# A change to a kernel

A Trainium2 kernel in raw Bass. Each change is traced through the code before it is run; then its result is given, and at the end why.

## The inputs

From the reference program:

~~~python
kernel_name = 'mk_cond_seq_d1_seqx_r8_fb9be7'
~~~

The reference program's inputs, by name, type and shape:

~~~text
x: float32 [32, 128, 144]
cond_1152: float32 [32, 144]
L0_cond_Wq: float32 [144, 144]
L0_cond_Wk: float32 [144, 144]
L0_cond_Wv: float32 [144, 144]
L0_cond_Wp: float32 [144, 144]
L0_cond_bp: float32 [144]
L0_cond_W1: float32 [144, 576]
L0_cond_b1: float32 [576]
L0_cond_W2: float32 [576, 144]
L0_cond_b2: float32 [144]
L0_cond_Wa: float32 [144, 864]
L0_cond_ba: float32 [864]
~~~

## The kernel

This version passes the check below. Parts that the changes do not touch are left out, as marked.

~~~python
from contextlib import ExitStack
import numpy as np
import concourse.bass as bass
from concourse import mybir
F32 = mybir.dt.float32
F32R = mybir.dt.float32r
BF16 = mybir.dt.bfloat16
ALU = mybir.AluOpType
ACT = mybir.ActivationFunctionType
AX = mybir.AxisListType
NB, T, D = 32, 128, 144
H = 16
HD = D // H
# ... lines 14 to 16 left out
KA = 128
KB = D - KA
HH = H // 2
FC = (FF + 127) // 128
FL = FF - (FC - 1) * 128
MASKED = -3.0e38
# ... lines 23 to 28 stand in the diff
    mod_dram = nc.dram_tensor("modulation", [NB, 6 * D], F32, kind="Internal").ap()
    ctx = ExitStack()
    with ctx:
        def sb(name, shape, dt=F32):
            return ctx.enter_context(nc.sbuf_tensor(name, shape, dt))
        def sem(name):
            return ctx.enter_context(nc.semaphore(name))
        def view(t, offset, dims, parts=128):
            width = int(np.prod(t.shape[1:]))
            return bass.AP(t, offset, [[width, parts], *dims])
        def slot_pair(p, q, k):
            offset, step = slots(q, k)
            return view(stack[p], offset, [[step, 2], [HS, H], [1, HD]])
# ... lines 42 to 48 stand in the diff
        w1_tail = sb("w1_tail", [3 * KB, FF])
# ... lines 50 to 55 left out
        wp_a = sb("wp_a", [128, D])
        wp_b = sb("wp_b", [KB + 1, D])
# ... lines 58 to 78 left out
        bcg = [sb(f"bcg{p}", [128, D]) for p in range(2)]
# ... lines 80 to 82 left out
        y3 = [sb(f"y3{p}", [128, YW], F32R) for p in range(2)]
# ... lines 84 to 94 stand in the diff
        ctxn = sb("ctxn", [128, D + 1])
        backT = sb("backT", [128, 2, 128])
        gated = sb("gated", [128, D])
        hT = [sb(f"hT{p}", [128, FC, 256]) for p in range(2)]
        gated2 = [sb(f"gated2{t}", [128, D]) for t in range(2)]
        bank = [ctx.enter_context(nc.psum_tensor(f"bank{i}", [128, 512], F32)) for i in range(8)]
        B_XT, B_QKV, B_QKT, B_CTX = 0, 1, 2, 7
# ... lines 102 to 108 stand in the diff
            "identities consts vconsts cond_act cond_T condT_ev mod_mm mod_ev weights w1_high w1_split "
# ... lines 110 to 132 stand in the diff
        block = ctx.enter_context(nc.Block())
        @block.sync
        def _(sp):
# ... lines 136 to 140 left out
            sp.dma_start(wa_a[:, :], Wa[0:KA, :]).then_inc(s["wa_in"], 16)
            sp.dma_start(wa_b[0:KB, :], Wa[KA:D, :]).then_inc(s["wa_in"], 16)
            sp.dma_start(wa_b[KB:KB + 1, :], ba.unsqueeze(0)).then_inc(s["wa_in"], 16)
# ... lines 144 to 146 left out
            for n, w in enumerate((Wq, Wk, Wv)):
                sp.dma_start(wqkv[:, n * D:(n + 1) * D], w[0:KA, :]).then_inc(s["wqkv_in"], 16)
# ... lines 149 to 152 left out
            sp.dma_start(wp_a[:, :], Wp[0:KA, :]).then_inc(s["wp_in"], 16)
            sp.dma_start(wp_b[0:KB, :], Wp[KA:D, :]).then_inc(s["wp_in"], 16)
            sp.dma_start(wp_b[KB:KB + 1, :], bp.unsqueeze(0)).then_inc(s["wp_in"], 16)
            sp.wait_ge(s["mod_out0"], 16)
# ... lines 157 to 174 stand in the diff
            load_x(3)
            sp.dma_start(w1[:, :], W1[0:KA, :]).then_inc(s["w1_in"], 16)
            sp.dma_start(w1_tail[:, :], thrice(W1, FF)).then_inc(s["w1_in"], 16)
            sp.dma_start(w2[:, 0:FC - 1, :], W2[0:(FC - 1) * 128, :].rearrange("(c p) d -> p c d", p=128))\
                .then_inc(s["w2_in"], 16)
            sp.dma_start(w2[0:FL, FC - 1, :], W2[(FC - 1) * 128:FF, :]).then_inc(s["w2_in"], 16)
            sp.dma_start(w2[FL:FL + 1, FC - 1, :], b2.unsqueeze(0)).then_inc(s["w2_in"], 16)
            with nc.allow_non_contiguous_dma(reason="the bias of the hidden layer, one element a partition"):
# ... lines 183 to 188 stand in the diff
            def load2(j, t):
                b = 2 * j + t
                if due(b - 1):
                    sp.wait_ge(s["ym2_ready"], b - 1)
                sp.dma_start(bcm[t][:, :], row(b, 3 * D, 2 * D)).then_inc(s[f"bc2_in{t}"], 16)
            def gate2(j, t):
# ... lines 195 to 197 left out
                sp.dma_start(bcg[t][:, :], row(b, 5 * D, D)).then_inc(s[f"bcg_in{t}"], 16)
            sp.wait_ge(s["mod_out1"], 16)
            sp.wait_ge(s["ym_ready"], NB)
# ... lines 201 to 223 left out
            sp.wait_ge(s["out_done"], 16 * NPAIR)
        @block.gpsimd
        def _(pool):
            g = nc.gpsimd
            g.memset(identf[:, :], 0.0)
            g.memset(identb[:, :], 0.0).then_inc(s["identities"], 1)
            pool.wait_ge(s["identities"], 1)
            for m in (identf, identb):
                last = g.affine_select(out=m[:, :], in_=m[:, :], compare_op=ALU.not_equal, fill=1.0, base=0,
# ... lines 233 to 254 stand in the diff
                pool.wait_ge(s[arrived], count)
                pool.wait_ge(s[ready], b + 1)
                g.tensor_tensor(ts[p][:, :], tn[p][:, :], bcm[p][:, D:2 * D], ALU.mult).then_inc(s[scaled], 1)
                pool.wait_ge(s[scaled], b + 1)
                g.tensor_tensor(ym[p][:, :], ts[p][:, :], bcm[p][:, 0:D], ALU.add).then_inc(s[ym_ready], 1)
                pool.wait_ge(s[ym_ready], b + 1)
                if due(used_count):
                    pool.wait_ge(s[used], used_count)
                standing()
                g.tensor_scalar(y3[p][:, 0:D], ym[p][:, :], 1.0, 0.0, ALU.mult, ALU.add).then_inc(s[yhi], 1)
                g.tensor_scalar(y3[p][:, Y_HI_B:Y_HI_B + KB], ym[p][:, KA:D], 1.0, 0.0, ALU.mult, ALU.add)
                pool.wait_ge(s[yhi], b + 1)
                g.tensor_tensor(y3[p][:, Y_LO_B:Y_LO_B + KB], ym[p][:, KA:D], y3[p][:, KA:D].bitcast(F32),
# ... lines 268 to 279 stand in the diff
                mid = slot_pair(p, 2, 2)
                g.tensor_scalar(mid, r, 1.0, 0.0, ALU.mult, ALU.add).then_inc(s["mid_ready"], 1)
# ... lines 282 to 289 stand in the diff
                                base=0, pattern=[[0, HH], [1, 128]], channel_multiplier=-1)\
                    .then_inc(s["p_ready"], 1)
            def split_w1():
# ... lines 293 to 300 left out
                g.tensor_tensor(w1_rest[2 * KB:3 * KB, :], w1_tail[2 * KB:3 * KB, :],
                                w1_rest[2 * KB:3 * KB, :].bitcast(F32), ALU.subtract)\
                    .then_inc(s["w1_split"], 1)
                pool.wait_ge(s["w1_split"], 1)
# ... lines 305 to 329 stand in the diff
        def _(act):
# ... lines 331 to 339 left out
            a.copy(condT[0:KB + 1, 1, :], bank[0][0:KB + 1, NB:2 * NB]).then_inc(s["condT_ev"], 1)
            deviation(1, 0, XG)
            for n in range(2):
                dst = mod[:, n * 3 * D:(n + 1) * 3 * D].rearrange("p (n d) -> p n d", n=3)
                src = bank[1 + n][0:NB, 0:3 * D].rearrange("p (n d) -> p n d", n=3)
# ... lines 345 to 375 stand in the diff
                        act.wait_ge(s["pv_done"], 2 * b + h - 1)
# ... lines 377 to 417 stand in the diff
                    n = 128 if c < FC - 1 else FL
                    act.wait_ge(s["w1_done"], FC * j + c + 1)
                    if c == 0:
                        if due(2 * j - 2):
                            act.wait_ge(s["w2_done"], 2 * j - 2)
# ... lines 423 to 431 stand in the diff
            with act.Fori(1, NPAIR // 2) as k:
# ... lines 433 to 435 left out
        def _(dve):
            v = nc.vector
            v.memset(cond_silu[:, D:D + 1], 1.0)
# ... lines 439 to 445 stand in the diff
                for b in range(n * XG, (n + 1) * XG):
                    last = v.bn_stats(st1[:, b, :], xr[:, b, :])
                last.then_inc(s["stats"], 1)
# ... lines 449 to 460 left out
            def inverse_deviation(times, lo, hi):
                g = slice(lo, hi)
                base = 4 * (times - 1)
# ... lines 464 to 469 left out
                dve.wait_ge(s["nchain"], base + 3)
                v.reciprocal(rstd[:, g], rsd[:, g]).then_inc(s["nchain"], 1)
                dve.wait_ge(s["nchain"], base + 4)
                v.tensor_scalar(rstd[:, g], rstd[:, g], 2.0, None, ALU.mult).then_inc(s["norm_ready"], 1)
                dve.wait_ge(s["norm_ready"], 2 * times - 1)
                v.scalar_tensor_tensor(out=nmr[:, g], in0=mean_sum[:, g], scalar=-0.5, in1=rstd[:, g],
                                       op0=ALU.mult, op1=ALU.mult).then_inc(s["norm_ready"], 1)
                dve.wait_ge(s["norm_ready"], 2 * times)
            def normalize(b, p, name, used):
                if due(b - 1):
                    dve.wait_ge(s[used], b - 1)
# ... lines 481 to 488 stand in the diff
                hi = slot_pair(p, 0, 0)
# ... lines 490 to 545 stand in the diff
            dve.wait_ge(s["stats"], 1)
# ... lines 547 to 555 left out
            v.tensor_tensor(wqkv_rest[2 * KB:3 * KB, :], wqkv_tail[2 * KB:3 * KB, :],
                            wqkv_rest[2 * KB:3 * KB, :].bitcast(F32), ALU.subtract).then_inc(s["weights"], 1)
# ... lines 558 to 571 left out
            def evacuate_y2(j, q):
                for t in range(2):
                    b = 2 * j + t
                    dve.wait_ge(s["xT2_done"], b + 1)
                    if t == 0:
                        if due(FC * j - FC):
                            dve.wait_ge(s["w1_done"], FC * j - FC)
                    v.tensor_copy(yT[q][:, 0:2, t * 128:(t + 1) * 128],
# ... lines 580 to 618 stand in the diff
                for t in range(2):
                    b = 2 * j + t
                    dve.wait_ge(s["w2_done"], b + 1)
                    dve.wait_ge(s[f"bcg_in{t}"], 16 * (NPAIR + 1) + 16 * j)
# ... lines 623 to 646 left out
        def _(pe):
            mmul = nc.tensor.matmul
            tr = nc.tensor.transpose
# ... lines 650 to 653 left out
            tr(bank[0][0:KB + 1, NB:2 * NB], cond_silu[:, KA:D + 1], identf[0:NB, 0:NB]).then_inc(s["cond_T"], 1)
            pe.wait_ge(s["condT_ev"], 1)
            pe.wait_ge(s["wa_in"], 48)
            for n in range(2):
                cols = slice(n * 3 * D, (n + 1) * 3 * D)
                mmul(bank[1 + n][0:NB, 0:3 * D], condT[:, 0, :], wa_a[:, cols], start=True, stop=False)
                mmul(bank[1 + n][0:NB, 0:3 * D], condT[0:KB + 1, 1, :], wa_b[:, cols],
                     start=False, stop=True).then_inc(s["mod_mm"], 1)
            def transpose_y(dst, src):
# ... lines 663 to 674 stand in the diff
                dst = bank[B_QKV][:, 0:3 * D]
                mmul(dst, yT[p][:, 0, 0:128], wqkv_hi[:, :], start=True, stop=False)
                mmul(dst, yT[p][:, 0, 0:128], wqkv_lo[:, :], start=False, stop=False)
# ... lines 678 to 685 stand in the diff
                    if due(b):
                        pe.wait_ge(s["kTev"], b)
                else:
                    pe.wait_ge(s["qTev"], b + 1)
                dst = bank[B_QKT][:, :].bitcast(BF16)
                for j in range(HH):
# ... lines 692 to 702 stand in the diff
                    last_max = 4 * b + 2 * h + n - 1
                    if due(last_max):
                        pe.wait_ge(s["max_done"], last_max)
                    mmul(bank[k][:, :].rearrange("p (h t) -> p h t", t=128), identb[:, :],
                         mask[:, :].unsqueeze(1).to_broadcast([128, HH // 2, 128]),
# ... lines 708 to 773 stand in the diff
            front_x(0, 1)
            pe.wait_ge(s["weights"], 2)
            pe.wait_ge(s["mod_ev"], 4)
# ... lines 777 to 811 stand in the diff
                    if due(b - 1):
                        pe.wait_ge(s["yT2_ready"], b - 1)
                    transpose_y(bank[t], y3[t]).then_inc(s["xT2_done"], 1)
            def expand(j, q, chunks):
                pe.wait_ge(s["yT2_ready"], 2 * j + 2)
                for c in chunks:
                    n = 128 if c < FC - 1 else FL
                    f = slice(c * 128, c * 128 + n)
                    dst = bank[H_BANK[c]][0:n, 0:256]
                    before = FC * j + c - 2 if c >= 3 else FC * (j - 1) + (FC - 1, FC, 3)[c]
                    if due(before):
                        pe.wait_ge(s["silu_done"], before)
                    mmul(dst, w1_hi[:, f], yT[q][:, 0, :], start=True, stop=False)
                    mmul(dst, w1_hi[:, f], yT[q][:, 1, :], start=False, stop=False)
                    mmul(dst, w1_lo[:, f], yT[q][:, 0, :], start=False, stop=False)
                    mmul(dst, w1_rest[:, f], yT[q][0:3 * KB, 2, :], start=False, stop=True)\
                        .then_inc(s["w1_done"], 1)
            def contract(j, q):
                for t in range(2):
# ... lines 831 to 833 left out
                    for c in range(FC):
# ... lines 835 to 837 left out
                        last = mmul(bank[5 + t][:, 0:D], hT[q][0:n, c, t * 128:(t + 1) * 128], w2[0:n, c, :],
                                    start=(c == 0), stop=(c == FC - 1))
                    last.then_inc(s["w2_done"], 1)
            def pair(j, q, front):
                expand(j, q, range(FC))
                if front:
# ... lines 844 to 864 stand in the diff
                pair(2 * k + 1, 1, True)
# ... lines 866 to 884 left out
~~~

## The check

Each version is built for the chip and then run in the instruction-level simulator with its race detector on. The run must end, and the outputs must be finite and agree with the reference within bounds. A version can fail by a data race, a semaphore race, a deadlock, NaN or inf, wrong values, a read of memory that it has not written, or a refusal by the build. The simulator fills memory that was never written with NaN and refuses most reads of bytes that still belong to an earlier tile.

## Change 1, to the kernel above

~~~diff
--- before.py
+++ after.py
@@ -23,6 +23,7 @@
 Y_LO_B, Y_HI_B, Y_LO_A = D, D + KB, D + 2 * KB
 YW = D + 2 * KB + KA
 HS = 64
+M_ROW = 6 * HD
 def slots(q, k):
     return q * HD, H * HS + (k - q) * HD
 def build(nc, x, cond, Wq, Wk, Wv, Wp, bp, W1, b1, W2, b2, Wa, ba, out):
@@ -42,7 +43,6 @@
         identf = sb("identf", [128, 128])
         identb = sb("identb", [128, 128], BF16)
         mask = sb("mask", [128, 128], BF16)
-        pick = sb("pick", [128, HH, 128], BF16)
         wqkv = sb("wqkv", [128, 3 * D])
         wqkv_tail = sb("wqkv_tail", [3 * KB, 3 * D])
         w1 = sb("w1", [128, FF])
@@ -84,11 +84,11 @@
         yT = [sb(f"yT{p}", [128, 3, 256], F32R) for p in range(2)]
         stack = [sb(f"stack{p}", [128, 2 * H * HS], BF16) for p in range(2)]
         resid = [sb(f"resid{p}", [128, 2 * D]) for p in range(2)]
-        vx = [sb(f"vx{p}", [128, H, HD + 1]) for p in range(2)]
-        qkT = [sb(f"qkT{p}", [128, 2, HH, 128], BF16) for p in range(2)]
+        vx = [sb(f"vx{u}", [128, H, HD + 1]) for u in range(4)]
+        qkT = [sb(f"qkT{u}", [128, 2, HH, 128], BF16) for u in range(4)]
         mx = sb("mx", [128, 2, HH])
-        mm = [sb(f"mm{h}", [128, 128], BF16) for h in range(2)]
-        mT = [sb(f"mT{h}", [128, 128], BF16) for h in range(2)]
+        mm = [sb(f"mm{h}", [128, 2, 2, HH // 2], BF16) for h in range(2)]
+        mT = [sb(f"mT{h}", [2 * HH, 128], BF16) for h in range(2)]
         P = [sb(f"P{h}", [128, HH, 128]) for h in range(2)]
         ctxT = sb("ctxT", [128, 4, 128])
         rden = sb("rden", [128, H])
@@ -102,7 +102,7 @@
         S_BANK = (3, 4)
         ST_BANK = (5, 6)
         H_BANK = (2, 3, 4, 2, 3)
-        m_slot = (bank[B_XT][:, 384:448].bitcast(BF16), bank[B_QKV][:, 448:512].bitcast(BF16))
+        m_slot = (bank[B_XT][0:2 * HH, 384:448].bitcast(BF16), bank[B_QKV][0:2 * HH, 448:512].bitcast(BF16))
         s = {n: sem(n) for n in (
             "x_in0 x_in1 x_in2 x_in3 cond_in wa_in wqkv_in w1_in wp_in w2_in b1_in "
             "mod_out0 mod_out1 bcm_in0 bcm_in1 bcg_in0 bcg_in1 out_done "
@@ -110,23 +110,23 @@
             "stats moments ve_ready sd_ready nchain norm_ready "
             "t_ready scaled ym_ready yhi_ready y_ready xT_done yT_ready qkv_done qk_high v_ready resid_ready "
             "mid_ready stack_ready dup_ready qT_done kT_done qTev kTev "
-            "s_done max_done mhi mm_ready mT_done mT_ev st_done exp_done p_ready pv_done "
+            "s_done max_done mhi mm_ready mT_done mT_ev m_placed0 m_placed1 st_done exp_done p_ready pv_done "
             "ctxT_ev tok_done rden_ready ctxn_ready back_done back_ev wp_done gated_read x1_ready stats2 "
             "bc2_in0 bc2_in1 t2_ready scaled2 ym2_ready yhi2_ready y2_ready xT2_done yT2_ready w1_done silu_done w2_done "
             "gated2_ready result_ready").split()}
         def due(count):
             return not (isinstance(count, int) and count <= 0)
-        def later(i, p, d):
-            return i + (p + d) // 2, (p + d) % 2
+        def later(i, u, d):
+            return i + (u + d) // 4, (u + d) % 4
         def sequences(eng, step):
-            step(0, 0, False, 3)
-            step(0, 1, True, 3)
-            step(1, 0, True, 3)
-            with eng.Fori(1, (NB - 4) // 2) as i:
-                step(i, 1, True, 3)
-                step(i + 1, 0, True, 3)
-            for b in range(NB - 3, NB):
-                step(b // 2, b % 2, True, NB - 1 - b)
+            for b in range(4):
+                step(0, b, min(b, 2), 3)
+            with eng.Fori(1, NB // 4 - 1) as i:
+                for u in range(4):
+                    step(i, u, 2, 3)
+            for b in range(NB - 4, NB + 1):
+                step(b // 4, b % 4, 2, NB - 1 - b)
+        LAST = (NB // 4 - 1, 3)
         XG = NB // 4
         NEARLY = NB - 4
         NPAIR = NB // 2
@@ -157,18 +157,33 @@
             def row(b, lo, n):
                 return mod_dram[bass.ds(b, 1), lo:lo + n].to_broadcast([128, n]) if not isinstance(b, int) \
                     else mod_dram[b:b + 1, lo:lo + n].to_broadcast([128, n])
-            def load_modulation(i, p):
-                b = 2 * i + p
+            def load_modulation(i, u):
+                b, p = 4 * i + u, u % 2
                 if due(b - 1):
                     sp.wait_ge(s["ym_ready"], b - 1)
                 sp.dma_start(bcm[p][:, :], row(b, 0, 2 * D)).then_inc(s[f"bcm_in{p}"], 16)
-            def step(i, p, tail, more):
-                b = 2 * i + p
-                if more >= 2:
-                    load_modulation(*later(i, p, 2))
+            def load_gate(i, u):
+                b, p = 4 * i + u, u % 2
                 if due(b - 1):
                     sp.wait_ge(s["gated_read"], b - 1)
                 sp.dma_start(bcg[p][:, :], row(b, 2 * D, D)).then_inc(s[f"bcg_in{p}"], 16)
+            def place_maxima(i, u, h):
+                b = 4 * i + u
+                sp.wait_ge(s["mT_ev"], 2 * b + h + 1)
+                for n in range(2):
+                    for w in range(2):
+                        r = 64 * n + M_ROW + w
+                        c = (2 * n + w) * HH // 2
+                        sp.dma_start(qkT[u][r:r + 1, 0, h * HH // 2:(h + 1) * HH // 2, :],
+                                     mT[h][c:c + HH // 2, :]).then_inc(s[f"m_placed{h}"], 16)
+            def step(i, u, behind, more):
+                if behind >= 1:
+                    load_gate(*later(i, u, -1))
+                if more >= 0:
+                    place_maxima(i, u, 0)
+                    place_maxima(i, u, 1)
+                if more >= 3:
+                    load_modulation(*later(i, u, 3))
             load_modulation(0, 0)
             load_modulation(0, 1)
             load_x(2)
@@ -183,6 +198,7 @@
                 sp.dma_start(b1c[:, 0:FC - 1], b1[0:(FC - 1) * 128].rearrange("(c p) -> p c", p=128))\
                     .then_inc(s["b1_in"], 16)
                 sp.dma_start(b1c[0:FL, FC - 1:FC], b1[(FC - 1) * 128:FF].unsqueeze(1)).then_inc(s["b1_in"], 16)
+            load_modulation(0, 2)
             sp.wait_ge(s["mod_ev"], 4)
             sp.dma_start(mod_dram[:, 3 * D:6 * D], mod[:, 3 * D:6 * D]).then_inc(s["mod_out1"], 16)
             sequences(sp, step)
@@ -233,22 +249,13 @@
                                        pattern=[[-1, 128]], channel_multiplier=1)
             last.then_inc(s["identities"], 1)
             g.memset(mask[:, :], 0.0)
-            g.memset(pick[:, :, :], 0.0)
-            g.memset(mm[0][:, :], 0.0)
-            g.memset(mm[1][:, :], 0.0)
             g.memset(ctxn[:, D:D + 1], 1.0)
-            g.memset(vx[0][:, :, :], 1.0)
-            g.memset(vx[1][:, :, :], 1.0).then_inc(s["consts"], 1)
+            for u in range(4):
+                last = g.memset(vx[u][:, :, :], 1.0)
+            last.then_inc(s["consts"], 1)
             pool.wait_ge(s["consts"], 1)
             g.affine_select(out=mask[:, :], in_=mask[:, :], compare_op=ALU.is_ge, fill=MASKED, base=0,
-                            pattern=[[-1, 128]], channel_multiplier=1)
-            g.affine_select(out=pick[:, :, :], in_=pick[:, :, :], compare_op=ALU.not_equal, fill=-1.0,
-                            base=0, pattern=[[-1, HH], [0, 128]], channel_multiplier=1)\
-                .then_inc(s["consts"], 1)
-            pool.wait_ge(s["consts"], 2)
-            g.affine_select(out=pick[:, :, :], in_=pick[:, :, :], compare_op=ALU.not_equal, fill=-1.0,
-                            base=-HH, pattern=[[-1, HH], [0, 128]], channel_multiplier=1)\
-                .then_inc(s["consts"], 1)
+                            pattern=[[-1, 128]], channel_multiplier=1).then_inc(s["consts"], 1)
             def standing():
                 pool.nop(nofuse=True)
             def modulate(b, p, ready, arrived, count, scaled, ym_ready, yhi, y_ready, used, used_count):
@@ -268,12 +275,12 @@
                                 ALU.subtract)
                 g.tensor_tensor(y3[p][:, Y_LO_A:YW], ym[p][:, 0:KA], y3[p][:, 0:KA].bitcast(F32), ALU.subtract)\
                     .then_inc(s[y_ready], 1)
-            def modulate1(i, p):
-                b = 2 * i + p
-                modulate(b, p, "t_ready", f"bcm_in{p}", 16 * i + 16, "scaled", "ym_ready", "yhi_ready", "y_ready",
+            def modulate1(i, u):
+                b, p = 4 * i + u, u % 2
+                modulate(b, p, "t_ready", f"bcm_in{p}", 16 * (2 * i + u // 2) + 16, "scaled", "ym_ready", "yhi_ready", "y_ready",
                          "xT_done", b - 1)
-            def split(i, p):
-                b = 2 * i + p
+            def split(i, u):
+                b, p = 4 * i + u, u % 2
                 pool.wait_ge(s["resid_ready"], b + 1)
                 standing()
                 r = view(resid[p], 0, [[D, 2], [HD, H], [1, HD]])
@@ -282,8 +289,8 @@
                 g.tensor_scalar(slot_pair(p, 3, 1), r, 1.0, 0.0, ALU.mult, ALU.add)
                 pool.wait_ge(s["mid_ready"], b + 1)
                 g.tensor_tensor(slot_pair(p, 5, 4), r, mid, ALU.subtract).then_inc(s["stack_ready"], 1)
-            def select(i, p, h):
-                b = 2 * i + p
+            def select(i, u, h):
+                b, p = 4 * i + u, u % 2
                 pool.wait_ge(s["exp_done"], 4 * b + 2 * h + 2)
                 standing()
                 g.affine_select(out=P[h][:, :, :], in_=P[h][:, :, :], compare_op=ALU.is_ge, fill=0.0,
@@ -305,25 +312,25 @@
             modulate1(0, 0)
             modulate1(0, 1)
             split(0, 0)
-            def step(i, p, tail, more):
-                if tail:
-                    select(*later(i, p, -1), 1)
-                if more >= 2:
-                    modulate1(*later(i, p, 2))
-                if not tail:
+            modulate1(0, 2)
+            def step(i, u, behind, more):
+                if more >= 1:
+                    split(*later(i, u, 1))
+                if behind >= 1:
+                    select(*later(i, u, -1), 0)
+                    select(*later(i, u, -1), 1)
+                else:
                     split_w1()
-                if more >= 1:
-                    split(*later(i, p, 1))
-                else:
+                if more >= 3:
+                    modulate1(*later(i, u, 3))
+                if more == 0:
                     modulate2(0)
-                select(i, p, 0)
             def modulate2(j):
                 for t in range(2):
                     b = 2 * j + t
                     modulate(b, t, "t2_ready", f"bc2_in{t}", 16 * j + 16, "scaled2", "ym2_ready", "yhi2_ready",
                              "y2_ready", "xT2_done", b - 1)
             sequences(pool, step)
-            select(NPAIR - 1, 1, 1)
             with pool.Fori(1, NPAIR) as j:
                 modulate2(j)
         @block.scalar
@@ -345,31 +352,31 @@
                 act.wait_ge(s["mod_mm"], n + 1)
                 a.copy(dst[:, 0:3:2, :], src[:, 0:3:2, :]).then_inc(s["mod_ev"], 1)
                 a.add(dst[:, 1, :], src[:, 1, :], 1.0).then_inc(s["mod_ev"], 1)
-            def evacuate_y(i, p):
-                b = 2 * i + p
+            def evacuate_y(i, u):
+                b, p = 4 * i + u, u % 2
                 act.wait_ge(s["xT_done"], b + 1)
                 a.copy(yT[p][:, 0:2, 0:128], bank[B_XT][:, 0:256].rearrange("p (c t) -> p c t", c=2))
                 a.copy(yT[p][0:3 * KB, 2, 0:128], bank[B_XT][0:3 * KB, 256:384]).then_inc(s["yT_ready"], 1)
-            def evacuate_qkv(i, p):
-                b = 2 * i + p
+            def evacuate_qkv(i, u):
+                b, p = 4 * i + u, u % 2
                 act.wait_ge(s["qkv_done"], b + 1)
                 if due(b - 1):
                     act.wait_ge(s["kT_done"], b - 1)
                 a.copy(slot_pair(p, 0, 0),
                        bank[B_QKV][:, 0:2 * D].rearrange("p (w h d) -> p w h d", w=2, h=H))\
                     .then_inc(s["qk_high"], 1)
-                if due(2 * b - 2):
-                    act.wait_ge(s["pv_done"], 2 * b - 2)
-                a.copy(vx[p][:, :, 0:HD], bank[B_QKV][:, 2 * D:3 * D].rearrange("p (h d) -> p h d", h=H))\
+                if due(2 * b - 6):
+                    act.wait_ge(s["pv_done"], 2 * b - 6)
+                a.copy(vx[u][:, :, 0:HD], bank[B_QKV][:, 2 * D:3 * D].rearrange("p (h d) -> p h d", h=H))\
                     .then_inc(s["v_ready"], 1)
-            def evacuate_mT(i, p, h):
-                b = 2 * i + p
+            def evacuate_mT(i, u, h):
+                b, p = 4 * i + u, u % 2
                 act.wait_ge(s["mT_done"], 2 * b + h + 1)
-                if due(4 * b + 2 * h - 2):
-                    act.wait_ge(s["st_done"], 4 * b + 2 * h - 2)
+                if due(64 * b):
+                    act.wait_ge(s[f"m_placed{h}"], 64 * b)
                 a.copy(mT[h][:, :], m_slot[h]).then_inc(s["mT_ev"], 1)
-            def exponentials(i, p, h, n):
-                b = 2 * i + p
+            def exponentials(i, u, h, n):
+                b, p = 4 * i + u, u % 2
                 act.wait_ge(s["st_done"], 4 * b + 2 * h + n + 1)
                 if n == 0:
                     if due(2 * b + h - 1):
@@ -377,41 +384,45 @@
                 a.activation(P[h][:, n * HH // 2:(n + 1) * HH // 2, :],
                              bank[ST_BANK[n]][:, :].rearrange("p (h t) -> p h t", t=128), ACT.Exp,
                              scale=SCALE).then_inc(s["exp_done"], 1)
-            def evacuate_ctx(i, p):
-                b = 2 * i + p
+            def evacuate_ctx(i, u):
+                b, p = 4 * i + u, u % 2
                 act.wait_ge(s["pv_done"], 2 * b + 2)
                 if due(b):
                     act.wait_ge(s["tok_done"], b)
                 a.copy(ctxT[:, :, :], bank[B_CTX][:, :].rearrange("p (g t) -> p g t", t=128))\
                     .then_inc(s["ctxT_ev"], 1)
-            def evacuate_back(i, p):
-                b = 2 * i + p
+            def evacuate_back(i, u):
+                b, p = 4 * i + u, u % 2
                 act.wait_ge(s["back_done"], b + 1)
                 if due(b):
                     act.wait_ge(s["wp_done"], b)
-                a.copy(backT[:, 0, :], bank[B_XT][:, 0:128])
-                a.copy(backT[0:KB + 1, 1, :], bank[B_XT][0:KB + 1, 128:256]).then_inc(s["back_ev"], 1)
+                a.copy(backT[:, 0, :], bank[B_CTX][:, 0:128])
+                a.copy(backT[0:KB + 1, 1, :], bank[B_CTX][0:KB + 1, 128:256]).then_inc(s["back_ev"], 1)
             evacuate_y(0, 0)
             evacuate_y(0, 1)
             evacuate_qkv(0, 0)
             deviation(2, XG, NB)
-            def step(i, p, tail, more):
-                if tail and more == 1:
+            def step(i, u, behind, more):
+                if more == 1:
                     deviation(3, 0, NEARLY)
                 if more >= 1:
-                    evacuate_qkv(*later(i, p, 1))
-                if tail:
-                    evacuate_ctx(*later(i, p, -1))
-                evacuate_mT(i, p, 0)
-                exponentials(i, p, 0, 0)
+                    evacuate_qkv(*later(i, u, 1))
+                if behind >= 2:
+                    evacuate_ctx(*later(i, u, -2))
+                if behind >= 1:
+                    exponentials(*later(i, u, -1), 0, 0)
+                    exponentials(*later(i, u, -1), 0, 1)
+                if behind >= 2:
+                    evacuate_back(*later(i, u, -2))
+                if more >= 0:
+                    evacuate_mT(i, u, 0)
+                if behind >= 1:
+                    exponentials(*later(i, u, -1), 1, 0)
+                    exponentials(*later(i, u, -1), 1, 1)
                 if more >= 2:
-                    evacuate_y(*later(i, p, 2))
-                evacuate_mT(i, p, 1)
-                exponentials(i, p, 0, 1)
-                if tail:
-                    evacuate_back(*later(i, p, -1))
-                exponentials(i, p, 1, 0)
-                exponentials(i, p, 1, 1)
+                    evacuate_y(*later(i, u, 2))
+                if more >= 0:
+                    evacuate_mT(i, u, 1)
             sequences(act, step)
             def hidden(j, q, chunks):
                 for c in chunks:
@@ -423,9 +434,9 @@
                     a.activation(hT[q][0:n, c, :], bank[H_BANK[c]][0:n, 0:256], ACT.Silu,
                                  bias=b1c[0:n, c:c + 1]).then_inc(s["silu_done"], 1)
             act.wait_ge(s["b1_in"], 32)
-            evacuate_ctx(NPAIR - 1, 1)
+            evacuate_ctx(*LAST)
             hidden(0, 0, (0,))
-            evacuate_back(NPAIR - 1, 1)
+            evacuate_back(*LAST)
             hidden(0, 0, range(1, FC))
             deviation(4, NEARLY, NB)
             hidden(1, 1, range(FC))
@@ -439,7 +450,8 @@
             for q in range(2):
                 v.memset(hT[q][FL:FL + 1, FC - 1, :], 1.0)
             for p in range(2):
-                v.memset(view(stack[p], 6 * HD, [[HS, 2 * H], [1, HS - 6 * HD]]), 0.0)
+                v.memset(view(stack[p], M_ROW, [[HS, H], [1, HS - M_ROW]]), 0.0)
+                v.memset(view(stack[p], H * HS + M_ROW, [[HS, H], [1, HS - M_ROW]]), -1.0)
             v.memset(bank[B_CTX][:, :], 0.0).then_inc(s["vconsts"], 1)
             def first_statistics(n):
                 dve.wait_ge(s[f"x_in{n}"], 16)
@@ -481,8 +493,8 @@
                 v.tensor_scalar(tn[p][:, :], xr[:, b, :] if isinstance(b, int) else xr[:, bass.ds(b, 1), :],
                                 rstd[:, bass.ds(b, 1)], nmr[:, bass.ds(b, 1)], ALU.mult, ALU.add)\
                     .then_inc(s[name], 1)
-            def residuals(i, p):
-                b = 2 * i + p
+            def residuals(i, u):
+                b, p = 4 * i + u, u % 2
                 dve.wait_ge(s["v_ready"], b + 1)
                 if due(b - 1):
                     dve.wait_ge(s["stack_ready"], b - 1)
@@ -490,56 +502,64 @@
                 v.tensor_tensor(resid[p][:, :].rearrange("p (w h d) -> p w h d", w=2, h=H),
                                 bank[B_QKV][:, 0:2 * D].rearrange("p (w h d) -> p w h d", w=2, h=H),
                                 hi, ALU.subtract).then_inc(s["resid_ready"], 1)
-            def copies(i, p):
+            def copies(i, u):
                 dve.wait_ge(s["qk_high"], 2 * i + p + 1)
                 hi = slot_pair(p, 0, 0)
                 v.tensor_copy(slot_pair(p, 1, 3), hi)
                 v.tensor_copy(slot_pair(p, 4, 5), hi).then_inc(s["dup_ready"], 1)
-            def maxima(i, p, h):
-                b = 2 * i + p
+            def maxima(i, u, h):
+                b, p = 4 * i + u, u % 2
                 for n, k in enumerate(S_BANK):
                     dve.wait_ge(s["s_done"], 4 * b + 2 * h + n + 1)
                     v.tensor_reduce(mx[:, h, n * HH // 2:(n + 1) * HH // 2],
                                     bank[k][:, :].rearrange("p (h t) -> p h t", t=128), AX.X, ALU.max)\
                         .then_inc(s["max_done"], 1)
+            def maxima_high(i, u, h):
+                b, p = 4 * i + u, u % 2
                 dve.wait_ge(s["max_done"], 4 * b + 2 * h + 2)
                 if due(2 * b + h - 1):
                     dve.wait_ge(s["mT_done"], 2 * b + h - 1)
-                v.tensor_copy(mm[h][:, 0:HH], mx[:, h, :]).then_inc(s["mhi"], 1)
+                v.tensor_copy(mm[h][:, :, 0, :], mx[:, h, :].rearrange("p (n c) -> p n c", n=2))\
+                    .then_inc(s["mhi"], 1)
+            def maxima_low(i, u, h):
+                b, p = 4 * i + u, u % 2
                 dve.wait_ge(s["mhi"], 2 * b + h + 1)
-                v.tensor_tensor(mm[h][:, HH:2 * HH], mx[:, h, :], mm[h][:, 0:HH], ALU.subtract)\
-                    .then_inc(s["mm_ready"], 1)
-            def evacuate_T(i, p, w):
-                b = 2 * i + p
+                v.tensor_tensor(mm[h][:, :, 1, :], mx[:, h, :].rearrange("p (n c) -> p n c", n=2),
+                                mm[h][:, :, 0, :], ALU.subtract).then_inc(s["mm_ready"], 1)
+            def evacuate_T(i, u, w):
+                b, p = 4 * i + u, u % 2
                 dve.wait_ge(s[("qT_done", "kT_done")[w]], b + 1)
-                if due(4 * b - 4):
-                    dve.wait_ge(s["st_done"], 4 * b - 4)
-                v.tensor_copy(qkT[p][:, w, :, :], bank[B_QKT][:, :].bitcast(BF16)
+                if due(4 * b - 12):
+                    dve.wait_ge(s["st_done"], 4 * b - 12)
+                v.tensor_copy(qkT[u][:, w, :, :], bank[B_QKT][:, :].bitcast(BF16)
                               .rearrange("p (j t) -> p j t", t=128)).then_inc(s[("qTev", "kTev")[w]], 1)
-            def divide(i, p):
-                b = 2 * i + p
+            def invert_sums(i, u):
+                b, p = 4 * i + u, u % 2
                 tok = bank[B_CTX][:, :].rearrange("p (h c) -> p h c", c=32)
                 dve.wait_ge(s["tok_done"], b + 1)
                 v.reciprocal(rden[:, :], tok[:, :, HD]).then_inc(s["rden_ready"], 1)
+            def divide(i, u):
+                b, p = 4 * i + u, u % 2
+                tok = bank[B_CTX][:, :].rearrange("p (h c) -> p h c", c=32)
                 dve.wait_ge(s["rden_ready"], b + 1)
                 if due(b):
                     dve.wait_ge(s["back_done"], b)
                 v.tensor_tensor(ctxn[:, 0:D].rearrange("p (h d) -> p h d", d=HD), tok[:, :, 0:HD],
                                 rden[:, :].unsqueeze(2).to_broadcast([128, H, HD]), ALU.mult)\
                     .then_inc(s["ctxn_ready"], 1)
-            def gate_attention(i, p):
-                b = 2 * i + p
+            def gate_attention(i, u):
+                b, p = 4 * i + u, u % 2
                 dve.wait_ge(s["wp_done"], b + 1)
-                dve.wait_ge(s[f"bcg_in{p}"], 16 * i + 16)
-                v.tensor_tensor(gated[:, :], bank[B_XT][:, 0:D], bcg[p][:, :], ALU.mult)\
+                dve.wait_ge(s[f"bcg_in{p}"], 16 * (2 * i + u // 2) + 16)
+                v.tensor_tensor(gated[:, :], bank[B_CTX][:, 0:D], bcg[p][:, :], ALU.mult)\
                     .then_inc(s["gated_read"], 1)
-            def add_attention(i, p):
-                b = 2 * i + p
+            def add_attention(i, u):
+                b, p = 4 * i + u, u % 2
                 dve.wait_ge(s["gated_read"], b + 1)
                 row = xr[:, bass.ds(b, 1), :]
                 v.tensor_tensor(row, row, gated[:, :].unsqueeze(1), ALU.add).then_inc(s["x1_ready"], 1)
-            def statistics(i, p):
-                b = 2 * i + p
+            def statistics(i, u):
+                b, p = 4 * i + u, u % 2
                 dve.wait_ge(s["x1_ready"], b + 1)
                 v.bn_stats(st2[:, bass.ds(b, 1), :], xr[:, bass.ds(b, 1), :]).then_inc(s["stats2"], 1)
             first_statistics(0)
@@ -580,39 +600,53 @@
                                   bank[t][:, 0:256].rearrange("p (c t) -> p c t", c=2))
                     v.tensor_copy(yT[q][0:3 * KB, 2, t * 128:(t + 1) * 128], bank[t][0:3 * KB, 256:384])\
                         .then_inc(s["yT2_ready"], 1)
-            def step(i, p, tail, more):
-                maxima(i, p, 0)
+            def step(i, u, behind, more):
                 if more >= 1:
-                    copies(*later(i, p, 1))
-                    residuals(*later(i, p, 1))
-                maxima(i, p, 1)
-                if tail:
-                    divide(*later(i, p, -1))
+                    copies(*later(i, u, 1))
+                    residuals(*later(i, u, 1))
+                if more >= 0:
+                    maxima(i, u, 0)
+                    maxima_high(i, u, 0)
+                if behind >= 2:
+                    invert_sums(*later(i, u, -2))
+                if more >= 0:
+                    maxima_low(i, u, 0)
+                if behind >= 2:
+                    divide(*later(i, u, -2))
+                if more >= 3:
+                    ib, ub = later(i, u, 3)
+                    normalize(4 * ib + ub, ub % 2, "t_ready", "scaled")
                 if more == 1:
                     inverse_deviation(3, 0, NEARLY)
+                if more >= 0:
+                    maxima(i, u, 1)
+                    maxima_high(i, u, 1)
+                if behind >= 2:
+                    gate_attention(*later(i, u, -2))
+                if more >= 0:
+                    maxima_low(i, u, 1)
                 if more >= 1:
-                    evacuate_T(*later(i, p, 1), 0)
-                    evacuate_T(*later(i, p, 1), 1)
-                if tail:
-                    gate_attention(*later(i, p, -1))
-                    add_attention(*later(i, p, -1))
-                if more >= 3:
-                    ia, pa = later(i, p, 3)
-                    normalize(2 * ia + pa, pa, "t_ready", "scaled")
-                if tail:
-                    statistics(*later(i, p, -1))
+                    evacuate_T(*later(i, u, 1), 0)
+                if more < 0:
+                    evacuate_y2(0, 0)
+                if behind >= 2:
+                    add_attention(*later(i, u, -2))
+                if more >= 1:
+                    evacuate_T(*later(i, u, 1), 1)
+                if behind >= 2:
+                    statistics(*later(i, u, -2))
                 if more == 2:
                     dve.wait_ge(s["stats2"], NEARLY)
                     moments(3, st2, 0, NEARLY)
                 if more == 1:
                     normalize2(0)
             sequences(dve, step)
-            evacuate_y2(0, 0)
             normalize2(1)
-            divide(NPAIR - 1, 1)
-            gate_attention(NPAIR - 1, 1)
-            add_attention(NPAIR - 1, 1)
-            statistics(NPAIR - 1, 1)
+            invert_sums(*LAST)
+            divide(*LAST)
+            gate_attention(*LAST)
+            add_attention(*LAST)
+            statistics(*LAST)
             dve.wait_ge(s["stats2"], NB)
             moments(4, st2, NEARLY, NB)
             def add_mlp(j):
@@ -663,12 +697,12 @@
                 tr(dst[:, 0:128], src[:, 0:KA].bitcast(F32), identf[:, :])
                 tr(dst[:, 128:256], src[:, Y_LO_A:YW].bitcast(F32), identf[:, :])
                 return tr(dst[0:3 * KB, 256:384], src[:, KA:KA + 3 * KB].bitcast(F32), identf[:, :])
-            def front_x(i, p):
-                b = 2 * i + p
+            def front_x(i, u):
+                b, p = 4 * i + u, u % 2
                 pe.wait_ge(s["y_ready"], b + 1)
                 transpose_y(bank[B_XT], y3[p]).then_inc(s["xT_done"], 1)
-            def front_qkv(i, p):
-                b = 2 * i + p
+            def front_qkv(i, u):
+                b, p = 4 * i + u, u % 2
                 pe.wait_ge(s["yT_ready"], b + 1)
                 if due(2 * b - 2):
                     pe.wait_ge(s["mT_ev"], 2 * b - 2)
@@ -678,8 +712,8 @@
                 mmul(dst, yT[p][:, 1, 0:128], wqkv_hi[:, :], start=False, stop=False)
                 mmul(dst, yT[p][0:3 * KB, 2, 0:128], wqkv_rest[:, :], start=False, stop=True)\
                     .then_inc(s["qkv_done"], 1)
-            def front_T(i, p, w):
-                b = 2 * i + p
+            def front_T(i, u, w):
+                b, p = 4 * i + u, u % 2
                 if w == 0:
                     pe.wait_ge(s["stack_ready"], b + 1)
                     pe.wait_ge(s["dup_ready"], b + 1)
@@ -692,11 +726,11 @@
                     src = stack[p][:, (w * H + 2 * j) * HS:(w * H + 2 * j + 2) * HS]
                     last = tr(dst[:, j * 128:(j + 1) * 128], src, identb[:, :])
                 last.then_inc(s[("qT_done", "kT_done")[w]], 1)
-            def operand(p, w, head):
+            def operand(u, w, head, rows):
                 r = 64 * (head % 2)
-                return qkT[p][r:r + 64, w, head // 2, :]
-            def scores_by_query(i, p, h):
-                b = 2 * i + p
+                return qkT[u][r:r + rows, w, head // 2, :]
+            def scores_by_query(i, u, h):
+                b, p = 4 * i + u, u % 2
                 if h == 0:
                     pe.wait_ge(s["kTev"], b + 1)
                 for n, k in enumerate(S_BANK):
@@ -708,66 +742,60 @@
                          start=True, stop=False, skip_group_check=True)
                     for c in range(HH // 2):
                         head = h * HH + 2 * c + n
-                        last = mmul(bank[k][:, c * 128:(c + 1) * 128], operand(p, 0, head), operand(p, 1, head),
+                        last = mmul(bank[k][:, c * 128:(c + 1) * 128], operand(u, 0, head, M_ROW), operand(u, 1, head, M_ROW),
                                     start=False, stop=True, skip_group_check=True)
                     last.then_inc(s["s_done"], 1)
-            def transpose_m(i, p, h, front):
-                b = 2 * i + p
+            def transpose_m(i, u, h, front):
+                b, p = 4 * i + u, u % 2
                 pe.wait_ge(s["mm_ready"], 2 * b + h + 1)
                 if h == 0:
-                    if due(b - 1):
-                        pe.wait_ge(s["gated_read"], b - 1)
+                    pe.wait_ge(s["yT_ready"], b + 2 if front else NB)
                 elif front:
                     pe.wait_ge(s["resid_ready"], b + 2)
                     pe.wait_ge(s["v_ready"], b + 2)
-                tr(m_slot[h], mm[h][:, :], identb[:, :]).then_inc(s["mT_done"], 1)
-            def scores_by_key(i, p, h, n):
-                b = 2 * i + p
+                tr(m_slot[h], mm[h][:, :, :, :].rearrange("p n w c -> p (n w c)"), identb[:, :]).then_inc(s["mT_done"], 1)
+            def scores_by_key(i, u, h, n):
+                b, p = 4 * i + u, u % 2
                 k = ST_BANK[n]
                 if n == 0:
-                    pe.wait_ge(s["mT_ev"], 2 * b + h + 1)
+                    pe.wait_ge(s[f"m_placed{h}"], 64 * b + 64)
                 last_exp = 4 * b + 2 * h + n - 1
                 if due(last_exp):
                     pe.wait_ge(s["exp_done"], last_exp)
                 for c in range(HH // 2):
-                    mmul(bank[k][:, c * 128:(c + 1) * 128], pick[:, n * HH // 2 + c, :], mT[h][:, :],
-                         start=(c == 0), stop=False, skip_group_check=True)
-                for c in range(HH // 2):
                     head = h * HH + 2 * c + n
-                    last = mmul(bank[k][:, c * 128:(c + 1) * 128], operand(p, 1, head), operand(p, 0, head),
-                                start=False, stop=True, skip_group_check=True)
+                    last = mmul(bank[k][:, c * 128:(c + 1) * 128], operand(u, 1, head, M_ROW + 2),
+                                operand(u, 0, head, M_ROW + 2), start=True, stop=True)
                 last.then_inc(s["st_done"], 1)
-            def weigh(i, p, h):
-                b = 2 * i + p
+            def weigh(i, u, h):
+                b, p = 4 * i + u, u % 2
                 pe.wait_ge(s["p_ready"], 2 * b + h + 1)
                 if h == 0:
                     if due(b):
-                        pe.wait_ge(s["ctxn_ready"], b)
+                        pe.wait_ge(s["gated_read"], b)
                 for g in range(2):
                     for q in range(4):
                         head = h * HH + 4 * g + q
                         slot = (head % 2) * (HH // 2) + (head % HH) // 2
                         last = mmul(bank[B_CTX][32 * q:32 * q + HD + 1, (2 * h + g) * 128:(2 * h + g + 1) * 128],
-                                    vx[p][:, head, :], P[h][:, slot, :], start=True, stop=True)
+                                    vx[u][:, head, :], P[h][:, slot, :], start=True, stop=True)
                 last.then_inc(s["pv_done"], 1)
-            def context_by_token(i, p):
-                b = 2 * i + p
+            def context_by_token(i, u):
+                b, p = 4 * i + u, u % 2
                 pe.wait_ge(s["ctxT_ev"], b + 1)
                 for g in range(4):
                     last = tr(bank[B_CTX][:, g * 128:(g + 1) * 128], ctxT[:, g, :], identf[:, :])
                 last.then_inc(s["tok_done"], 1)
-            def context_back(i, p, more):
-                b = 2 * i + p
+            def context_back(i, u):
+                b, p = 4 * i + u, u % 2
                 pe.wait_ge(s["ctxn_ready"], b + 1)
-                if more >= 2:
-                    pe.wait_ge(s["yT_ready"], b + 4)
-                tr(bank[B_XT][:, 0:128], ctxn[:, 0:KA], identf[:, :])
-                tr(bank[B_XT][0:KB + 1, 128:256], ctxn[:, KA:D + 1], identf[:, :]).then_inc(s["back_done"], 1)
-            def project(i, p):
-                b = 2 * i + p
+                tr(bank[B_CTX][:, 0:128], ctxn[:, 0:KA], identf[:, :])
+                tr(bank[B_CTX][0:KB + 1, 128:256], ctxn[:, KA:D + 1], identf[:, :]).then_inc(s["back_done"], 1)
+            def project(i, u):
+                b, p = 4 * i + u, u % 2
                 pe.wait_ge(s["back_ev"], b + 1)
-                mmul(bank[B_XT][:, 0:D], backT[:, 0, :], wp_a[:, :], start=True, stop=False)
-                mmul(bank[B_XT][:, 0:D], backT[0:KB + 1, 1, :], wp_b[:, :], start=False, stop=True)\
+                mmul(bank[B_CTX][:, 0:D], backT[:, 0, :], wp_a[:, :], start=True, stop=False)
+                mmul(bank[B_CTX][:, 0:D], backT[0:KB + 1, 1, :], wp_b[:, :], start=False, stop=True)\
                     .then_inc(s["wp_done"], 1)
             front_x(0, 0)
             pe.wait_ge(s["yT_ready"], 1)
@@ -777,35 +805,58 @@
             front_qkv(0, 0)
             front_T(0, 0, 0)
             front_T(0, 0, 1)
-            pe.wait_ge(s["consts"], 3)
+            pe.wait_ge(s["resid_ready"], 1)
+            pe.wait_ge(s["v_ready"], 1)
+            front_qkv(0, 1)
+            pe.wait_ge(s["consts"], 2)
             pe.wait_ge(s["wp_in"], 48)
-            def step(i, p, tail, more):
-                scores_by_query(i, p, 0)
+            def step(i, u, behind, more):
+                one, two = later(i, u, -1), later(i, u, -2)
+                if more >= 0:
+                    scores_by_query(i, u, 0)
+                if behind >= 1:
+                    scores_by_key(*one, 0, 0)
+                if behind >= 2:
+                    context_by_token(*two)
+                if behind >= 1:
+                    scores_by_key(*one, 0, 1)
+                if more >= 0:
+                    scores_by_query(i, u, 1)
+                if behind >= 1:
+                    scores_by_key(*one, 1, 0)
+                if behind >= 2:
+                    context_back(*two)
+                if behind >= 1:
+                    scores_by_key(*one, 1, 1)
+                if more >= 0:
+                    transpose_m(i, u, 0, more >= 1)
                 if more >= 1:
-                    front_qkv(*later(i, p, 1))
-                if tail:
-                    weigh(*later(i, p, -1), 1)
-                scores_by_query(i, p, 1)
-                transpose_m(i, p, 0, False)
-                if tail:
-                    context_by_token(*later(i, p, -1))
-                scores_by_key(i, p, 0, 0)
+                    front_T(*later(i, u, 1), 0)
+                if more < 0:
+                    front_x2(0)
+                if behind >= 2:
+                    project(*two)
                 if more >= 2:
-                    front_x(*later(i, p, 2))
-                scores_by_key(i, p, 0, 1)
-                transpose_m(i, p, 1, more >= 1)
+                    front_x(*later(i, u, 2))
+                if more >= 0:
+                    transpose_m(i, u, 1, more >= 1)
+                if more < 0:
+                    expand(0, 0, (0,))
+                if behind >= 1:
+                    weigh(*one, 0)
                 if more >= 1:
-                    front_T(*later(i, p, 1), 0)
-                if tail:
-                    context_back(*later(i, p, -1), more)
-                scores_by_key(i, p, 1, 0)
-                scores_by_key(i, p, 1, 1)
-                if more >= 1:
-                    front_T(*later(i, p, 1), 1)
-                if tail:
-                    project(*later(i, p, -1))
-                weigh(i, p, 0)
+                    front_T(*later(i, u, 1), 1)
+                if more >= 2:
+                    front_qkv(*later(i, u, 2))
+                if more < 0:
+                    expand(0, 0, (1, 2))
+                if behind >= 1:
+                    weigh(*one, 1)
             def front_x2(j):
+                if isinstance(j, int) and j == 0:
+                    pe.wait_ge(s["mT_ev"], 2 * NB)
+                    pe.wait_ge(s["w1_split"], 1)
+                    pe.wait_ge(s["w2_in"], 48)
                 for t in range(2):
                     b = 2 * j + t
                     pe.wait_ge(s["y2_ready"], b + 1)
@@ -844,21 +895,11 @@
                     front_x2(j + 1)
                 contract(j, q)
             sequences(pe, step)
-            last = (NPAIR - 1, 1)
-            pe.wait_ge(s["w1_split"], 1)
-            pe.wait_ge(s["w2_in"], 48)
-            pe.wait_ge(s["mT_ev"], 2 * NB)
-            pe.wait_ge(s["gated_read"], NB - 1)
-            front_x2(0)
-            weigh(*last, 1)
-            expand(0, 0, (0,))
-            context_by_token(*last)
-            expand(0, 0, (1,))
-            context_back(*last, 0)
-            expand(0, 0, (2,))
-            project(*last)
-            expand(0, 0, (3, 4))
-            pe.wait_ge(s["gated_read"], NB)
+            context_by_token(*LAST)
+            expand(0, 0, (3,))
+            context_back(*LAST)
+            expand(0, 0, (4,))
+            project(*LAST)
             front_x2(1)
             contract(0, 0)
             with pe.Fori(0, (NPAIR - 2) // 2) as k:
~~~

### Trace

1. The diff, hunk by hunk.
 - `M_ROW = 6 * HD` = 54.
 - `pick` removed.
 - `vx` and `qkT` grow to four buffers; `mm` becomes [128,2,2,4], `mT` [16,128].
 - `m_slot` narrows to 16 partitions of banks 0 and 1.
 - New semaphores `m_placed0/1`; `later` and `sequences` step by four; `LAST` = (7, 3).
 - SP: `load_gate`, `place_maxima`, new `step`, early `load_modulation(0, 2)`.
 - Pool: `consts` counts two; `modulate1`, `split`, `select` reindexed, step reordered.
 - Scalar: evacuations reindexed, `backT` from bank 7, `exponentials` one step behind.
 - Vector: `stack` memsets of 0 and -1, `copies`, `maxima` split, `evacuate_T`, `invert_sums`, `divide`, new step.
 - PE: `front_qkv` two ahead, `scores_by_key` one behind, context work in bank 7, extra step.

2. Does the new schedule cover the sequences once each? The prologue gives b = 0..3 with behind 0, 1, 2, 2. `Fori(1, 7)` gives i = 1..6, so b = 4..27. The tail runs `range(28, 33)`, with more = 3, 2, 1, 0, -1. At b = 32, `one` is `later(8, 0, -1)`: 8 + (-1)//4 = 7, (-1)%4 = 3, which is 31, and `two` is 30. The last one, 31, is finished with `LAST`. Coverage is whole.

3. Are the new operand rows right? In `scores_by_query` K is 54 rows. In `scores_by_key` K is 56, rows 54 and 55 being the maxima on the q side and -1 on the k side. The Vector memsets write zeros at offset 54 of the q half and -1.0 at `H * HS + M_ROW` of the k half. `place_maxima` sends r = 54, 55, 118, 119 in slab w = 0, from `mT` rows c = 0, 4, 8, 12, four rows each. The `mm` order (n, w, c) gives row (2n + w)*4 + c. These match, and the product subtracts high plus low maxima.

4. Are the placements ordered? `sp.wait_ge(s["mT_ev"], 2 * b + h + 1)` precedes four DMAs, each adding 16, so one h adds 64 per sequence. PE waits `m_placed{h}` for 64b + 64, a full total, and the next batch cannot start before the scalar copy, which itself waits 64b. b = 0 waits 64, b = 5 waits 384, b = 31 waits 2048. Partial DMA counts therefore cannot meet the wait early: the Trainium skill's "DMA: Bandwidth & Descriptors" says only the full total means landed data, and every wait here is a full total with no later batch in flight.

5. Is a `qkT` buffer reused too soon? `evacuate_T` for b writes slot u, last used by b - 4, whose final `st_done` is 4(b - 4) + 4 = 4b - 12, exactly the wait. For `vx`, the last `pv_done` of b - 4 is 2(b - 4) + 2 = 2b - 6, also exact.

6. Now the reindexed Vector helpers. Every other one opens with `b, p = 4 * i + u, u % 2`. `copies` does not:
 `def copies(i, u):`
 `dve.wait_ge(s["qk_high"], 2 * i + p + 1)`
 `hi = slot_pair(p, 0, 0)`.
 The parameter is now `u`, so what is `p`? It is not assigned in `copies`. The enclosing `_(dve)` holds `for p in range(2): v.memset(view(stack[p], M_ROW, ...))`, so `p` resolves there as a closure variable. Python leaves it at 1 after the loop, so no NameError arises on the printed lines. An unseen reassignment between is not printed.

7. What does `copies(0, 0)` do with p = 1? Its call stands in left-out lines, but it must exist: the steps start with `copies` for b = 1, and PE's `front_T(0, 0, 0)` needs `dup_ready` at 1. The wait becomes `qk_high >= 2 * 0 + 1 + 1` = 2. The intended value was 1. It would also copy within `stack[1]` rather than `stack[0]`.

8. Who raises `qk_high` to 2? Only `evacuate_qkv`. The scalar prologue calls it for (0, 0), giving 1. The second is `evacuate_qkv(*later(0, 0, 1))` in step (0, 0), which opens with `act.wait_ge(s["qkv_done"], 2)`.

9. Who raises `qkv_done` to 2? PE's `front_qkv(0, 1)`. Its order in the PE prologue is `front_qkv(0, 0)`, `front_T(0, 0, 0)`, `front_T(0, 0, 1)`, the waits on `resid_ready` and `v_ready`, then `front_qkv(0, 1)`. `front_T(0, 0, 0)` opens with `pe.wait_ge(s["stack_ready"], 1)` and `pe.wait_ge(s["dup_ready"], 1)`.

10. Who raises `dup_ready` to 1? Only the last copy in `copies`. So Vector waits for scalar's second `qk_high`, that increment needs PE's second `qkv_done`, and PE waits for Vector's first `dup_ready`. PE takes its instructions in program order, so `front_qkv(0, 1)` cannot be brought ahead of the wait. The cycle closes at the first sequence, with `qk_high` = 1, `qkv_done` = 1, `dup_ready` = 0.

11. Could `residuals(0, 0)` or another producer break it? `residuals` increments only `resid_ready`, and Pool's `split(0, 0)` only `mid_ready` and `stack_ready`. Neither touches the three semaphores. The cycle stands whatever the order of the hidden calls.

12. Could something fail before that point? Prologue accesses include x loads, normalisation for early sequences and `front_x`. Bank 7 has only its memset. The copies on `stack[1]` never start. PE's `consts` wait of 2 comes after the stall, and the Pool supplies exactly two increments. Nothing printed in the prologue races or reads unwritten bytes before the stall.

13. What would follow if a hidden line left `p` at 0? The first wait would be satisfied, but `stack[1]` would never receive slots 1 and 4 on the q side and 3 and 5 on the k side, and the odd sequences would transpose unwritten bytes. Neither value of a fixed `p` gives a working kernel; the printed loop gives 1.

14. Weighing: the schedule, the buffer distances, the row placement and the DMA totals close. The fault is the missing rebinding in `copies`, which turns its first wait into 2. It is certain on every schedule and met in the prologue, ahead of any effect of the wrong buffer. The forecast is a hang, with an unwritten read as the remote alternative.

Verdict before the run: it deadlocks (chance of passing: 2 in 100).

### Result

The version deadlocked.

~~~text
DeadlockException: Deadlock detected!
simulate(): machine quiescent with 24 timeline(s) still parked — deadlock:
  core 0 I-1579: parked on SemWait { wait: SyncWait { sync_type: semaphore, id: 143, ant_name: Some("qk_high"), wait_mode: sem_ge_imm, wait_value: Some(2), wait_reg: None }, receive_overhead_ns: 7 }
  core 0 I-2690: parked on SemWait { wait: SyncWait { sync_type: semaphore, id: 147, ant_name: Some("stack_ready"), wait_mode: sem_ge_imm, wait_value: Some(1), wait_reg: None }, receive_overhead_ns: 12 }
  core 0 I-477: parked on SemWait { wait: SyncWait { sync_type: semaphore, id: 145, ant_name: Some("resid_ready"), wait_mode: sem_ge_imm, wait_value: Some(1), wait_reg: None }, receive_overhead_ns: 8 }
[cut]
~~~

## Trying a fix

Steps 6 to 10 found this fault. I-1579, parked on `qk_high` at 2, is the wait of `copies(0, 0)` with the enclosing `p` of 1; I-2690 on `stack_ready` and I-477 on `resid_ready` wait behind it. `copies` needs its own `b` and `p`, as its neighbours have.

~~~diff
--- before.py
+++ after.py
@@ -504,5 +504,6 @@
                                 hi, ALU.subtract).then_inc(s["resid_ready"], 1)
             def copies(i, u):
-                dve.wait_ge(s["qk_high"], 2 * i + p + 1)
+                b, p = 4 * i + u, u % 2
+                dve.wait_ge(s["qk_high"], b + 1)
                 hi = slot_pair(p, 0, 0)
                 v.tensor_copy(slot_pair(p, 1, 3), hi)
~~~

The first wait becomes 1, which the prologue's `evacuate_qkv(0, 0)` supplies, and the copies then fill `stack[b % 2]` for every sequence. That releases `residuals`, `split(0, 0)` and the transposes. Waits of the new schedule were never run past sequence 0, so a second fault may show: in the placements into `qkT`, in bank 7, or in the last step where `front_x2(0)` meets the attention work. Recounted, their waits close, which leaves passing likely. Chance of passing: 88 in 100.

The patched version failed with a data race.

~~~text
PsumBankConflict: PSUM bank conflict (core 0): Activation READ(bank0) and the earlier PE WRITE(bank0) both use PSUM bank 0, partitions 0-31, and nothing orders them: the earlier instruction is PE instruction #68 and engine Activation is only synchronized with PE instructions through #57. Two engines may not access one 2048-byte PSUM bank within the same 32-partition quadrant at the same time, reads included and whether or not their bytes overlap (here partitions 0-47 on PE and 0-15 on Activation): the bank is one single-ported RAM per partition and the hardware does not arbitrate. On trn2 the NEFF runs to completion and NRT reports TRAINIUM_NC_ERROR_TYPE_PSUM_COLLISION (NRT_EXEC_COMPLETED_WITH_ERR, code 1004), a colliding read can return corrupted data and a colliding Activation or DVE write is mostly dropped; measured for every pairing of a PE write, an Activation read or write and a DVE read or write in one block, clean across quadrants and across banks. Order the two with a semaphore wait, or put them on different banks. (neuron-cc's scheduler fences such pairs, in a pass concours
~~~

### A second try, on top of the first

The first fault is gone; one that it hid now shows. The message, cut at its end, has Activation reading bank 0, partitions 0-15, and an earlier PE write on partitions 0-47. The read fits `evacuate_mT(0, 0, 0)` on the 16 rows of `m_slot[0]`; the write fits the last transpose of `front_x(0, 2)`, of `3 * KB` = 48 rows. PE now runs `transpose_m(i, u, 0, ...)`, `front_T`, then `front_x` two ahead, without waiting for `mT_ev`. Before, `scores_by_key(i, p, 0, 0)` stood in between and waited for it; the change moved it a step back and onto `m_placed`. For sequence b, `front_x` has to await the h = 0 copy of b - 2, count 2(b - 2) + 1 = 2b - 3. Bank 1 is covered: `front_qkv` awaits 2b - 2, and `front_x2(0)` awaits `2 * NB`.

~~~diff
--- before.py
+++ after.py
@@ -702,4 +702,6 @@
                 b, p = 4 * i + u, u % 2
                 pe.wait_ge(s["y_ready"], b + 1)
+                if due(2 * b - 3):
+                    pe.wait_ge(s["mT_ev"], 2 * b - 3)
                 transpose_y(bank[B_XT], y3[p]).then_inc(s["xT_done"], 1)
             def front_qkv(i, u):
~~~

Sequences 0 and 1 skip the wait, and sequence 2 waits for 1. No cycle arises: `evacuate_mT` for h = 0 stands before `evacuate_y` in the scalar step, and what precedes it needs only matmuls that PE issued earlier. Transposes of the maxima on bank 0 already wait for `yT_ready`, and banks 2 to 7 recount as guarded. The risk left is another unordered pair deeper in the schedule or in its tail. Chance of passing: 85 in 100.

The patched version passed the check.

The pass confirms both hunks together; the first alone failed, the second alone was not run, and the patched version was not run on a chip. The second cures the race at its exact count: it orders `front_x` after the scalar copy that reads the same bank and quadrant. The wait could also stand in PE's `step`. "needs only matmuls that PE issued earlier" is false: `evacuate_mT` also waits for `m_placed0` or `m_placed1`, raised by SP's DMAs. That I-477 waits behind `copies` rests on left-out calls.

## Why change 1 failed

The deciding rule comes from the code: a wait must be met by increments that do not themselves depend on it. Before the change the helper's own parameter was `p`, so the wait came to b + 1 and the copies went to the right buffer. A chip would hang as well, since the second increment of `qk_high`, which would meet the wait, itself depends on it.

The second fault falls under a rule of PSUM, which the message states and the Trainium skill's "PSUM — Partial Sum Buffer" gives too: two engines may not access one bank within the same 32-partition quadrant at the same time, even at different bytes. `m_slot[0]` lies in columns 384 to 447 and `transpose_y` writes columns 0 to 383, so disjoint columns were no protection. What protected the scalar read was PE's program order behind a wait for `mT_ev`, kept for another purpose, the use of `mT` as an operand. The change moved `scores_by_key` into the next step, after `front_x` two ahead, where PE now reads the maxima in `qkT` behind a wait for `m_placed`, and the order went with that move.

The trace in hindsight. Steps 6 to 10 decided it, on the unbound `p` and the wait of 2. Step 10 is inexact: "PE waits for Vector's first `dup_ready`". The message shows waits parked on `stack_ready` >= 1 and `resid_ready` >= 1; by the code these are PE's earlier wait in `front_T` and Pool's in `split`; `dup_ready` is the next wait and closes the same cycle. The result settles the doubt in steps 6 and 13: `p` was 1. Steps 7 and 11 rested on left-out prologue calls. Step 14's "the schedule" closes too much: no step examined bank 0, where the second run found a bank conflict that the deadlock had hidden. The patched version passed with both waits in place.

To carry over. When helpers are reindexed by renaming a parameter, check each body for the old name: an enclosing loop variable can supply a stale value silently, and a wait computed from it must be compared with the increments that can arrive without it. When a step is reordered, list also what each moved wait ordered besides its own operand, such as another engine's read of a shared PSUM bank.
